# A change to a kernel

A Trainium2 kernel in raw Bass. Each change is traced through the code before it is run; then its result is given, and at the end why.

## The inputs

From the reference program:

~~~python
kernel_name = 'mk_adj_preln_d4_adj_r2_b0b21a'
~~~

The reference program's inputs, by name, type and shape:

~~~text
x: float32 [32, 256, 256]
adj: int32 [256, 256]
L0_gnn_W: float32 [256, 512]
L0_gnn_b: float32 [256]
L1_gnn_W: float32 [256, 256]
L1_gnn_a_src: float32 [256]
L1_gnn_a_dst: float32 [256]
L2_gnn_Wq: float32 [256, 256]
L2_gnn_bq: float32 [256]
L2_gnn_Wk: float32 [256, 256]
L2_gnn_bk: float32 [256]
L2_gnn_Wv: float32 [256, 256]
L2_gnn_bv: float32 [256]
L2_gnn_Wo: float32 [256, 256]
L2_gnn_bo: float32 [256]
L3_gnn_W_heads: float32 [4, 256, 256]
L3_gnn_a_heads: float32 [4, 512]
L3_gnn_W_out: float32 [1024, 256]
L3_gnn_a_out: float32 [512]
L3_gnn_w1: float32 [256, 256]
L3_gnn_b1: float32 [256]
L3_gnn_w2: float32 [256, 256]
L3_gnn_b2: float32 [256]
L3_gnn_ln_gamma: float32 [256]
L3_gnn_ln_beta: float32 [256]
~~~

## The kernel

This version passes the check below. Parts that the changes do not touch are left out, as marked.

~~~python
import concourse.bass as bass
from concourse import mybir
from contextlib import ExitStack
def adj_preln_kernel(nc, x, adj, adj_t, L0_W_t, L0_b, L1_W, L1_a_src, L1_a_dst,
                     Wq_t, bq, Wk_t, bk, Wv_t, bv, Wo_t, bo,
                     W_heads, a_heads, W_out, a_out, w1, b1, w2, b2, gamma, beta, out):
    F32, F32R = mybir.dt.float32, mybir.dt.float32r
    F16, BF16, I32 = mybir.dt.float16, mybir.dt.bfloat16, mybir.dt.int32
    ALU, ACT, AX = mybir.AluOpType, mybir.ActivationFunctionType, mybir.AxisListType
    B, N, D = x.shape
    P = 128
    C = N // P
    assert N == D == 2 * P
    HQ = 8
    DH = D // HQ
    HG = W_heads.shape[0]
# ... lines 17 to 19 left out
    SLOPE = [0.2] + [0.01] * (HG + 1)
    GOUT = HG + 1
    WC = D + 2
    VC = 3 * DH + 1
    BANK = 512
    PARTS = ((0, 0), (0, 1), (1, 0))
    XB, XI, PT = 4, 2, 2
    ctx = ExitStack()
    with ctx:
        def sb(name, shape, dt=F32):
            return ctx.enter_context(nc.sbuf_tensor(name, shape, dt))
        def sem(name):
            return ctx.enter_context(nc.semaphore(name))
        w0 = sb("w0", [P, 2, 2 * C, D], F32R)
        w1g = sb("w1g", [P, 2, C, WC], F32R)
        wq = sb("wq", [P, 2, C, D], F32R)
# ... lines 36 to 42 stand in the diff
        at = sb("at", [P, 2, C, N], F32R)
        maskp = sb("maskp", [P, C, N])
        mask3p = sb("mask3p", [P, C, N])
        deg = sb("deg", [P, C])
        has = sb("has", [P, C])
        degb = sb("degb", [P, C, D])
        bo_nan = sb("bo_nan", [P, C, D])
# ... lines 50 to 57 left out
        ident = sb("ident", [P, P])
# ... lines 59 to 74 left out
        cx = sb("cx", [P, C, D])
        hT3 = sb("hT3", [P, 2, C, N], F32R)
        whs = [sb(f"whs{k}", [P, 2, C, D], F32R) for k in range(HG)]
        tb3 = [sb(f"tb3{k}", [P, C, N]) for k in range(2)]
        ea3 = [sb(f"ea3{k}", [P, C, N]) for k in range(2)]
        eb3 = sb("eb3", [P, C, N])
        pT3 = [sb(f"pT3{k}", [P, 2, C, N], F32R) for k in range(PT)]
# ... lines 82 to 106 stand in the diff
            return ps[:, k * BANK:(k + 1) * BANK].rearrange("p (c n) -> p c n", c=2)
        def wh1_banks():
            return ps[:, BX1 * BANK:(BX1 + 2) * BANK].rearrange("p (c n) -> p c n", c=2)
        def f(t):
            return t.bitcast(F32)
        def wh_parts(g):
            return wp1 if g == 0 else whs[(g - 1) % HG]
# ... lines 114 to 117 left out
        def tb(g):
            return tb1 if g == 0 else tb3[g % 2]
        def ea(g):
            return ea1 if g == 0 else ea3[g % 2]
        def eb(g):
            return eb1 if g == 0 else eb3
        def pT(g):
# ... lines 125 to 130 stand in the diff
        loaded = [sem(f"loaded{k}") for k in range(XI)]
        lent = [t[:] for t in (lg[0], lg[1], pb[0], pb[1], cx, rb, fu, ea3[0], ea3[1], eb3, tb3[0], tb3[1], tb1, ea1, eb1)]
        adj_i, adjt_i, adj_f, adjt_f, linked = lent[-5:]
        NST = len(lent)
        products = rb5, fu5
        def halves(w, k):
            return w[k * D:(k + 1) * D, :].rearrange("(c p) n -> p c n", p=P)
# ... lines 138 to 145 left out
        NU = len(units)
# ... lines 147 to 155 left out
        staged = [sem(f"staged{k}") for k in range((NU + 1) // 2)]
        vectors_in = sem("vectors_in")
        small = sem("small")
        adj_in = sem("adj_in")
        split_hi = sem("split_hi")
        split_lo = {False: sem("split_lo_scored"), True: sem("split_lo_plain")}
        adjacency_made = sem("adjacency_made")
# ... lines 163 to 169 stand in the diff
            @block.sync
            def _(sp):
                def load(n):
                    if NST - 5 <= n < NST:
                        sp.wait_ge(adjacency_made, 1)
                    if n >= NST:
                        is_plain = units[n - NST][2] is None
                        sp.wait_ge(split_lo[is_plain],
                                   sum((g is None) == is_plain for _, _, g in units[:n - NST + 1]))
                    sp.dma_start(stage[n], units[n][0]).then_inc(staged[n // 2], 16)
                sp.dma_start(adj_i.bitcast(I32), adj.rearrange("(c p) n -> p c n", p=P)).then_inc(adj_in, 16)
                sp.dma_start(adjt_i.bitcast(I32), adj_t.rearrange("(c p) n -> p c n", p=P)).then_inc(adj_in, 16)
                for n in range(4):
                    load(n)
                sp.dma_start(aout_b[:, 0, :], bcast(a_out[0:D])).then_inc(vectors_in, 16)
                sp.dma_start(aout_b[:, 1, :], bcast(a_out[D:2 * D])).then_inc(vectors_in, 16)
                for k, (a, b) in enumerate(avecs):
                    sp.dma_start(avec[k][:, 0, :], bcast(a)).then_inc(vectors_in, 16)
                    sp.dma_start(avec[k][:, 1, :], bcast(b)).then_inc(vectors_in, 16)
                sp.dma_start(degb[:, 0, :], bcast(L0_b)).then_inc(vectors_in, 16)
                sp.dma_start(bo_nan[:, 0, :], bcast(bo)).then_inc(vectors_in, 16)
                for n in range(4, NST - 5):
                    load(n)
                for dst, v in ((bv_b, bv), (b2_b, b2), (gamma_b, gamma), (beta_b, beta)):
                    sp.dma_start(dst[:], bcast(v)).then_inc(small, 16)
                for dst, v in ((bq_c, bq), (bk_c, bk), (b1_c, b1)):
                    with nc.allow_non_contiguous_dma(reason="bias columns, once"):
                        sp.dma_start(dst[:], column(v)).then_inc(small, 16)
                for u in range(XI):
                    sp.dma_start(xin[u][:], x[u].rearrange("(c p) d -> p c d", p=P)).then_inc(first_x, 16)
# ... lines 200 to 222 left out
            def _(dve):
                step = 0
                def chain(ins):
                    nonlocal step
                    step += 1
                    ins.then_inc(made, 1)
                    dve.wait_ge(made, step)
# ... lines 230 to 246 left out
                for n, (_, dst, g) in enumerate(units):
                    if g is None:
                        continue
                    dve.wait_ge(staged[n // 2], all_staged(n))
                    for c in range(C):
                        for k in range(2):
# ... lines 253 to 269 stand in the diff
            a("stats", n, VE, 0.68, ago("rows", n) if n < 4 else ago("final"), *src)
            a("aggr", n, VE, 0.19, ("stats", n))
            a("var", n, VE, 0.11, ("aggr", n))
            a("inv_std", n, PO, 0.78, ("var", n))
        def transposed(a, t, *src):
            a("rows_T", t, TE, 0.44, *src)
            a("rows_hi", t, SC, 0.5, ("rows_T", t))
            a("rows_lo", t, VE, 0.6, ("rows_hi", t))
        def product(a, name, k, early, late):
            a(name + "_hi_part", k, TE, 0.93, *early)
# ... lines 280 to 288 stand in the diff
            a("biases", g, VE, 0.2, ("leaky_top", g))
            for c in range(C):
                a("exps", C * g + c, SC, 0.8, ("biases", g),
                  ("larger", C * (g - 1) + c) if g > 1 else ago("larger", C * (GOUT if g else 0) + c),
                  ("probs_T", g - 2) if g > 2 else ago("probs_T", (0, HG + 1, HG)[g]))
                a("larger", C * g + c, VE, 0.36, ("exps", C * g + c))
# ... lines 295 to 297 left out
        def attended(a, g, bank_free, out_free):
            a("probs_T", g, TE, 0.44, ("scale", g) if g else ("larger", C - 1), *bank_free)
            a("probs_hi", g, SC, 0.5, ("probs_T", g), ("attend", g - PT) if g > PT else ago("ffn2") if g else None)
            a("probs_lo", g, VE, 0.6, ("probs_hi", g))
            if 1 <= g <= HG:
                a("attend", g, TE, 1.4, ("probs_lo", g), ("wh_lo", g), *out_free)
            else:
                product(a, "attend", g, (("probs_hi", g), ("wh_lo", g)) + out_free, (("probs_lo", g),))
# ... lines 306 to 334 left out
        def layer_2(a):
# ... lines 336 to 353 left out
            for h in range(HQ):
# ... lines 355 to 361 left out
                if h % 2:
                    a("gather", h // 2, VE, 0.6, ("values", h), ("normal", h // 2 - 1))
                    a("normal", h // 2, VE, 0.27, ("gather", h // 2))
            transposed(a, TR_CTX, ("normal", HQ // 2 - 1))
            product(a, "wo", 0, (("rows_hi", TR_CTX),), (("rows_lo", TR_CTX),))
            a("x3", 0, VE, 0.6, ("wo", 0), ("x_bo", 0))
        def layer_3(a):
# ... lines 369 to 384 stand in the diff
                product(a, "join", g, (("hid_hi", g), ago("y")), (("hid_lo", g),))
            g = GOUT
            a("cols", g, VE, 1.4, ("join", HG))
            a("spread", g, TE, 0.45, ("cols", g))
            weights(a, g, tuple(("exps", C * (g - 2) + c) for c in range(C)))
            softmax(a, g)
# ... lines 391 to 405 left out
        def arrange():
# ... lines 407 to 409 left out
                def a(name, k, engine, cost, *after):
                    names[name, k] = dict(step=(name, k, u), engine=engine, cost=cost, rest=0.0, ready=0.0, then=[],
                                          after=[p for p in after if p] + [(name, k - 1), ago(name, k)])
# ... lines 413 to 439 left out
            while ready:
                start, st = min(((max(free[st["engine"]], st["ready"]), st) for st in ready),
                                key=lambda of: (round(of[0] / GRAIN), -of[1]["rest"]))
# ... lines 443 to 450 left out
            assert len(order) == len(todo)
            return order
        GRAIN, LEAN = 0.1, 15.0
        def of(u, k, n):
            return u * n + k + 1
        TR_CTX, TR_HEADS, TR_OUT = 3, 4, 5
# ... lines 457 to 463 stand in the diff
            return (hT1, hT1, hT2, hT2, hT3, hT5)[t]
        LN_TR = (0, 1, 2, TR_HEADS)
        def head(g, u):
            return u + 1 if g == 0 else of(u, g - 1, GOUT)
        def head_chunk(g, c, u):
            return C * (head(g, u) - 1) + c + 1
        def each(name, n):
            return [sem(f"{name}{k}") for k in range(n)]
        def gat(name):
            pair = each(name, 2)
            return lambda g: pair[min(g, 1)]
        rows_ready, rows_T, rows_hi, rows_lo = (each(n, 6) for n in ("rows_ready", "rows_T", "rows_hi", "rows_lo"))
        var_ready, rstd_ready = each("var_ready", 5), each("rstd_ready", 5)
        deg_ready, bo_ready, beta_ready = sem("deg_ready"), sem("bo_ready"), sem("beta_ready")
# ... lines 478 to 484 stand in the diff
        elu_relu, elu_exp, elu_done = sem("elu_relu"), sem("elu_exp"), sem("elu_done")
        hid_hi, hid_lo, joined = sem("hid_hi"), sem("hid_lo"), sem("joined")
        v_done, q_done, k_done = sem("v_done"), sem("q_done"), sem("k_done")
        q_full, q_hi, q_lo = sem("q_full"), sem("q_hi"), sem("q_lo")
        k_full, k_hi, k_lo = sem("k_full"), sem("k_hi"), sem("k_lo")
        v_full, v_a, v_r, v_b, v_c = (sem(n) for n in ("v_full", "v_a", "v_r", "v_b", "v_c"))
        s_done, min_ready, p_done, p_turned = (sem(n) for n in ("s_done", "min_ready", "p_done", "p_turned"))
        pT16_hi, pT16_lo, o_done, o_used = (sem(n) for n in ("pT16_hi", "pT16_lo", "o_done", "o_used"))
        wo_done = sem("wo_done")
        f1_done, f1_full, f1_hi, f1_lo, f2_done = (sem(n) for n in ("f1_done", "f1_full", "f1_hi", "f1_lo", "f2_done"))
        ob_ready, y_done = sem("ob_ready"), sem("y_done")
        vstep = sem("vstep")
        def batch(t, b):
            return t[b].rearrange("(c p) d -> p c d", p=P)
        def run_steps(block, order):
            @block.sync
            def _(sp):
                def load(_, u):
                    if u >= XI:
                        sp.wait_ge(rows_ready[0], u - XI + 1)
                        sp.wait_ge(deg_ready, u - XI + 1)
                        sp.dma_start(xin[u % XI][:], batch(x, u)).then_inc(loaded[u % XI], 16)
# ... lines 507 to 515 stand in the diff
            @block.gpsimd
            def _(pool):
                def inverse_std(n, u):
                    pool.wait_ge(var_ready[n], u + 1)
                    pool.tensor_tensor(rstd[n][:], ve[n][:], pow_half[:], ALU.pow).then_inc(rstd_ready[n], 1)
                def x_deg(_, u):
                    if u >= XI:
# ... lines 523 to 526 left out
                def scale(g, u):
                    if g >= GOUT:
                        return
                    pool.wait_ge(sum_ready, head(g, u))
# ... lines 531 to 534 left out
                def low_of_q(_, u):
                    pool.wait_ge(q_hi, u + 1)
                    pool.tensor_tensor(qp[:, 1], lg[1][:], f(qp[:, 0]), ALU.subtract).then_inc(q_lo, 1)
                def value_rest(_, u):
                    pool.wait_ge(v_a, u + 1)
                    pool.tensor_tensor(pb[0][:], lg[0][:], v_part(0), ALU.subtract).then_inc(v_r, 1)
                def value_third(_, u):
                    pool.wait_ge(v_b, u + 1)
                    pool.tensor_tensor(v_part(2), as_heads(pb[0]), v_part(1), ALU.subtract).then_inc(v_c, 1)
                def x_bo(_, u):
                    pool.wait_ge(rows_ready[2], u + 1)
# ... lines 546 to 551 left out
                def low_of_hidden(g, u):
# ... lines 553 to 555 left out
                    pool.tensor_tensor(hid[g % 2][:, 1], fu[:], f(hid[g % 2][:, 0]), ALU.subtract).then_inc(hid_lo, 1)
                def out_b2(_, u):
                    pool.wait_ge(rows_T[TR_OUT], u + 1)
# ... lines 559 to 561 left out
                program = dict(inv_std=inverse_std, x_deg=x_deg, scale=scale, q_lo=low_of_q, v_r=value_rest,
# ... lines 563 to 567 left out
            def _(act):
                def high_of_rows(t, u):
                    act.wait_ge(rows_T[t], u + 1)
                    if t == 0 and u:
                        act.wait_ge(wh_done(0), u)
                    act.activation(rows_parts(t)[:, 0], bank(rows_bank(t)),
                                   ACT.Relu if t in LN_TR else ACT.Copy).then_inc(rows_hi[t], 1)
                def high_of_mj(_, u):
                    act.wait_ge(mj_done, u + 1)
                    act.activation(wp1[:, 0], bank(BY1), ACT.Copy).then_inc(mj_hi, 1)
                def high_of_weights(g, u):
                    if g == 0:
                        act.wait_ge(cols_ready(0), u + 1)
                    elif g < GOUT:
                        act.wait_ge(wh_done(g), of(u, g - 1, HG))
                    else:
# ... lines 584 to 593 stand in the diff
                    if g > 1:
                        act.wait_ge(larger_done(g), head_chunk(g - 1, c, u))
                    elif u:
                        act.wait_ge(larger_done(g), head_chunk(g and GOUT, c, u - 1))
                    if g > 2:
                        act.wait_ge(pT_done(g), head(g - 2, u))
                    elif u:
                        act.wait_ge(pT_done(g), head((0, HG + 1, HG)[g], u - 1))
                    act.activation(ea(g)[:, c, :], tb(g)[:, c, :], ACT.Exp, bias=bias1[g][:, c:c + 1], scale=-1.0)
                    act.activation(eb(g)[:, c, :], tb(g)[:, c, :], ACT.Exp, bias=bias2[g][:, c:c + 1],
                                   scale=-SLOPE[g]).then_inc(exp_done(g), 1)
                def scale_last(g, u):
                    if g < GOUT:
                        return
                    act.wait_ge(sum_ready, head(g, u))
# ... lines 609 to 611 left out
                def high_of_attention(g, u):
                    act.wait_ge(pT_done(g), head(g, u))
                    if g > PT:
                        act.wait_ge(pv_done(g), head(g - PT, u))
                    elif g % PT == HG % PT and g and u:
                        act.wait_ge(f2_done, u)
                    act.activation(pT(g)[:, 0], bank(probs_bank(g)), ACT.Copy).then_inc(pT_hi(g), 1)
                def relu_of_negated(g, u):
                    act.wait_ge(pv_done(g), head(g, u))
                    act.activation(rb[:], bank(BY), ACT.Relu, scale=-1.0).then_inc(elu_relu, 1)
                def elu_exponential(g, u):
                    act.wait_ge(elu_relu, head(g, u))
                    act.activation(rb[:], rb[:], ACT.Exp, scale=-1.0).then_inc(elu_exp, 1)
# ... lines 625 to 635 left out
                def value_first(_, u):
                    act.wait_ge(v_full, u + 1)
                    act.activation(v_part(0), as_heads(lg[0]), ACT.Copy).then_inc(v_a, 1)
                def value_second(_, u):
                    act.wait_ge(v_r, u + 1)
                    act.activation(v_part(1), as_heads(pb[0]), ACT.Copy).then_inc(v_b, 1)
# ... lines 642 to 651 left out
                def high_of_turned(h, u):
# ... lines 653 to 655 left out
                    act.activation(pT16[h % 2][:, 0], bank(BB), ACT.Copy).then_inc(pT16_hi, 1)
                def high_of_hidden(g, u):
                    act.wait_ge(elu_done, of(u, g - 1, HG))
                    if g > 2:
                        act.wait_ge(joined, of(u, g - 3, HG))
                    act.activation(hid[g % 2][:, 0], fu[:], ACT.Copy).then_inc(hid_hi, 1)
                def whole_ffn(_, u):
                    act.wait_ge(f1_done, u + 1)
                    for c in range(C):
                        act.activation(rb5[:, c, :], bank(BJ)[:, c, :], ACT.Relu,
                                       bias=b1_c[:, c:c + 1]).then_inc(f1_full, 1)
# ... lines 667 to 673 stand in the diff
                               f1_full=whole_ffn, f1_hi=high_of_ffn)
                for name, k, u in order:
                    if name in program:
                        program[name](k, u)
            @block.tensor
            def _(pe):
                LEFT_FRESH = {False: ((0, 0), (0, 1)), True: ((1, 0),), None: PARTS}
                RIGHT_FRESH = {False: ((0, 0), (1, 0)), True: ((0, 1),), None: PARTS}
                def product(dst, lhs, rhs, terms, passes, low, opens=True, closes=True):
                    n = 0
                    for t in range(terms):
                        for a, b in passes[low]:
                            n += 1
                            last = pe.matmul(dst, lhs(a, t), rhs(b, t), start=(not low and opens and n == 1),
                                             stop=(low is not False and closes
                                                   and n == terms * len(passes[low])))
                    return last
                def blk(k):
                    return slice(k * P, (k + 1) * P)
                def one_bank(c, low):
                    return (low is None or c == 0), (low is None or c == C - 1)
                def rows_from(k, src, w, low):
                    for c in range(C):
                        last = product(bank(k)[:, c, :], lambda a, t: src[:, a, t, blk(c)],
                                       lambda b, t: w[:, b, t, :], C, LEFT_FRESH, low, *one_bank(c, low))
                    return last
# ... lines 700 to 704 left out
                def transpose_to(k, src):
                    for kc in range(C):
                        for c in range(C):
                            last = pe.transpose(bank(k)[:, kc, blk(c)], src[:, c, blk(kc)], ident[:])
                    return last
                def transpose_rows(t, u):
                    pe.wait_ge(rows_ready[t], u + 1)
                    if t == 1:
# ... lines 713 to 727 stand in the diff
                        pe.wait_ge(rows_hi[0], u + 1)
                        if u:
                            pe.wait_ge(x2_done, u)
                        rows_from(BY1, hT1, w0[:, :, C:2 * C, :], low)
                    else:
                        pe.wait_ge(rows_lo[0], u + 1)
                        rows_from(BY1, hT1, w0[:, :, C:2 * C, :], low).then_inc(mj_done, 1)
                def layer0_own(_, u):
                    pe.wait_ge(rows_lo[0], u + 1)
                    rows_from(BX1, hT1, w0[:, :, 0:C, :], None).then_inc(mi_done, 1)
                def layer0_sum(_, u):
                    pe.wait_ge(mj_lo, u + 1)
                    columns_from(BY1, wp1, at, None).then_inc(amj_done, 1)
                def spread_targets(g, u, low):
                    if low:
                        pe.wait_ge(rows_lo[1], u + 1)
                    else:
                        pe.wait_ge(rows_hi[1], u + 1)
                    last = product(bank(BY1)[:, 0, :], lambda a, t: w1g[:, a, t, D + 1:WC].broadcast_to([P, P]),
# ... lines 747 to 761 stand in the diff
                    for c in range(C):
                        last = pe.matmul(bank(BX)[:, 0, blk(c)], colso[:, 1, c:c + 1].broadcast_to([P, P]),
                                         ident[:], start=True, stop=True)
                    last.then_inc(dbc_done(g), 1)
                def first_weights(_, u):
                    pe.wait_ge(rows_lo[1], u + 1)
                    product(wh1_banks()[:, 0, 0:WC], lambda a, t: hT1[:, a, t, blk(0)],
                            lambda b, t: w1g[:, b, t, :], C, LEFT_FRESH, None)
                def second_weights(_, u):
# ... lines 771 to 788 stand in the diff
                    else:
                        pe.wait_ge(larger_done(0), head_chunk(0, C - 1, u))
# ... lines 791 to 797 stand in the diff
                        pe.wait_ge(tmin_done(g), head(g, u))
                    transpose_to(probs_bank(g), ea(g)).then_inc(pT_done(g), 1)
                def attend_in_head(g, u):
# ... lines 801 to 807 stand in the diff
                def attend_in_rows(g, u, low):
                    if not low:
                        pe.wait_ge(pT_hi(g), head(g, u))
                        pe.wait_ge(wh_lo(g), head(g, u))
                        if g:
                            pe.wait_ge(elu_done, of(u, HG - 1, HG))
                    else:
                        pe.wait_ge(pT_lo(g), head(g, u))
# ... lines 816 to 832 left out
                def value(_, u, low):
                    if not low:
                        pe.wait_ge(rows_hi[2], u + 1)
# ... lines 836 to 850 left out
                def key(_, u):
                    pe.wait_ge(rows_lo[2], u + 1)
                    columns_from(BA, hT2, wk, None).then_inc(k_done, 1)
                def scores(h, u):
# ... lines 855 to 870 left out
                def values(h, u):
# ... lines 872 to 876 left out
                    for c in range(C):
                        at0 = BV * BANK + ((h % 2) * C + c) * VC
# ... lines 879 to 882 left out
                def context_out(_, u, low):
                    if not low:
                        pe.wait_ge(rows_hi[TR_CTX], u + 1)
                        rows_from(BA, hT2, wo, low)
                    else:
                        pe.wait_ge(rows_lo[TR_CTX], u + 1)
                        rows_from(BA, hT2, wo, low).then_inc(wo_done, 1)
                def ffn_in(_, u, low):
                    if not low:
                        pe.wait_ge(rows_hi[TR_OUT], u + 1)
                        columns_from(BJ, hT5, wf1, low)
                    else:
                        pe.wait_ge(rows_lo[TR_OUT], u + 1)
                        columns_from(BJ, hT5, wf1, low).then_inc(f1_done, 1)
                def ffn_out(_, u, low):
                    if not low:
                        pe.wait_ge(f1_hi, u + 1)
                        rows_from(BJ, f1p, wf2, low)
                    else:
# ... lines 902 to 912 stand in the diff
                for name, k, u in order:
                    if name in program:
# ... lines 915 to 921 stand in the diff
            @block.vector
            def _(dve):
                marks = {}
                count = [0]
                def mark(ins, key):
                    count[0] += 1
                    ins.then_inc(vstep, 1)
                    marks[key] = count[0]
                def after(key):
                    if key in marks:
                        dve.wait_ge(vstep, marks[key])
                def norm_src(n, u):
                    return xin[u % XI] if n == 0 else fu5 if n == 4 else xs[u % XB]
                def stats_of(n, u):
# ... lines 936 to 941 left out
                    if u:
                        dve.wait_ge(rows_ready[row_of(n)] if n < 4 else x_final, u)
# ... lines 944 to 968 left out
                def low_of_rows(t, u):
                    dve.wait_ge(rows_hi[t], u + 1)
                    src = bank(rows_bank(t))
                    dst, hi = rows_parts(t)[:, 1], f(rows_parts(t)[:, 0])
                    if t in LN_TR:
                        ins = dve.scalar_tensor_tensor(out=dst, in0=src, scalar=0.0, in1=hi,
                                                       op0=ALU.max, op1=ALU.subtract)
                    else:
                        ins = dve.tensor_tensor(dst, src, hi, ALU.subtract)
# ... lines 978 to 1003 left out
                def x_plus_context(_, u):
                    dve.wait_ge(wo_done, u + 1)
                    dve.wait_ge(bo_ready, u + 1)
                    xu = xs[u % XB]
                    dve.tensor_tensor(xu[:], xu[:], bank(BA), ALU.add).then_inc(x3_done, 1)
                def source_and_target_columns(g, u):
                    if g == 0:
                        dve.wait_ge(wh_done(0), u + 1)
# ... lines 1012 to 1018 stand in the diff
                        for k in (1, 0):
                            for c in range(C):
                                last = dve.tensor_tensor_reduce(
                                    out=(ea3[0], eb3)[k][:, c, :], in0=bank(BJ)[:, c, :], in1=aout_b[:, k, :],
                                    scale=1.0 - 2.0 * k, scalar=0.0, op0=ALU.mult, op1=ALU.add,
                                    accum_out=colso[:, k, c:c + 1])
# ... lines 1025 to 1040 stand in the diff
                            scalar=3.0e38, op0=ALU.add, op1=ALU.min, accum_out=dmin[g][:, c:c + 1])
                    last.then_inc(tmin_done(g), 1)
                def top_logit(g, u):
                    dve.wait_ge(tmin_done(g), head(g, u))
                    if 1 <= g <= HG:
                        dve.wait_ge(s_cols_ready, u + 1)
                    else:
                        dve.wait_ge(cols_ready(g), u + 1)
                    mark(dve.tensor_tensor(zz[g][:], source_cols(g), dmin[g][:], ALU.subtract), ("zz", g))
# ... lines 1050 to 1053 left out
                def exp_biases(g, u):
                    after(("mm", g))
                    dve.tensor_tensor(bias1[g][:], source_cols(g), mm[g][:], ALU.subtract)
                    dve.scalar_tensor_tensor(out=bias2[g][:], in0=source_cols(g), scalar=SLOPE[g], in1=mm[g][:],
                                             op0=ALU.mult, op1=ALU.subtract).then_inc(bias_ready(g), 1)
                def larger_branch(k, u):
                    g, c = k // C, k % C
                    dve.wait_ge(exp_done(g), head_chunk(g, c, u))
                    dve.scalar_tensor_tensor(out=ea(g)[:, c, :], in0=ea(g)[:, c, :], scalar=1.0,
                                             in1=eb(g)[:, c, :], op0=ALU.mult, op1=ALU.max,
                                             accum_out=psums[g][:, c:c + 1]).then_inc(larger_done(g), 1)
                def inverse_sums(g, u):
                    dve.wait_ge(larger_done(g), head_chunk(g, C - 1, u))
                    if g:
                        dve.reciprocal(rs[g][:], psums[g][:]).then_inc(sum_ready, 1)
# ... lines 1069 to 1071 left out
                        mark(dve.tensor_tensor(rs[0][:], rs[0][:], has[:], ALU.mult), ("rs", 0))
# ... lines 1073 to 1076 left out
                def elu(g, u):
# ... lines 1078 to 1102 left out
                def score_minimum(h, u):
# ... lines 1104 to 1108 left out
                    for c in range(C):
                        last = dve.tensor_tensor_reduce(
                            out=lg[h % 2][:, c, :], in0=bank(BA)[:, c, :], in1=maskp[:, c, :],
                            scale=1.0, scalar=3.0e38, op0=ALU.add, op1=ALU.min,
                            accum_out=hmin[h % 2][:, c:c + 1])
# ... lines 1114 to 1162 left out
                program = dict(stats=stats_of, aggr=aggregate, var=variance, rows=norm_rows, rows_lo=low_of_rows,
                               mj_lo=low_of_mj, x_mi=x_plus_own, x1=x_plus_neighbours,
                               cols=source_and_target_columns, wh_lo=low_of_weights, tmin=masked_minimum, top=top_logit,
                               leaky_top=leaky_top, biases=exp_biases, larger=larger_branch, inv_sum=inverse_sums,
                               probs_lo=low_of_attention, elu=elu, x2=x_plus_attention, hid_lo=low_of_last_head,
# ... lines 1168 to 1200 left out
~~~

## The check

Each version is built for the chip and then run in the instruction-level simulator with its race detector on. The run must end, and the outputs must be finite and agree with the reference within bounds. A version can fail by a data race, a semaphore race, a deadlock, NaN or inf, wrong values, a read of memory that it has not written, or a refusal by the build. The simulator fills memory that was never written with NaN and refuses most reads of bytes that still belong to an earlier tile.

## Change 1, to the kernel above

~~~diff
--- before.py
+++ after.py
@@ -36,7 +36,8 @@
         wk = sb("wk", [P, 2, C, D], F32R)
         wv = sb("wv", [P, 2, C, D], F32R)
         wo = sb("wo", [P, 2, C, D], F32R)
-        wh = sb("wh", [P, 2, HG * C, WC], F32R)
+        wh = sb("wh", [P, 2, HG * C, D], F32R)
+        wst = sb("wst", [P, 2, C, P], F32R)
         wout = sb("wout", [P, 2, HG * C, D], F32R)
         wf1 = sb("wf1", [P, 2, C, D], F32R)
         wf2 = sb("wf2", [P, 2, C, D], F32R)
@@ -82,25 +83,27 @@
         rb = sb("rb", [P, C, N])
         fu = sb("fu", [P, C, N])
         hid = [sb(f"hid{k}", [P, 2, C, N], F32R) for k in range(2)]
-        hT5 = sb("hT5", [P, 2, C, N], F32R)
+        hT5 = whs[HG - 1]
+        tbc = sb("tbc", [P, HG, N])
+        st_rows = tb3[1][:, 0, :]
+        t_dram = nc.dram_tensor("t_dram", (2, HG, N), F32).ap()
         rb5 = sb("rb5", [P, C, N])
         f1p = pT3[HG % PT]
         fu5 = sb("fu5", [P, C, D])
-        def by_layer(name, shape):
-            return [sb(f"{name}{g}", shape) for g in range(HG + 2)]
+        def columns_of(name, n):
+            t = sb(name, [P, n * C])
+            return [t[:, C * k:C * k + C] for k in range(n)]
         cols0 = sb("cols0", [P, C])
         cols3 = sb("cols3", [P, C, HG])
         colso = sb("colso", [P, 2, C])
-        dmin, zz, mm = by_layer("dmin", [P, C]), by_layer("zz", [P, C]), by_layer("mm", [P, C])
-        bias1, bias2 = by_layer("bias1", [P, C]), by_layer("bias2", [P, C])
-        psums, rs = by_layer("psums", [P, C]), by_layer("rs", [P, C])
+        dmin, zz, mm, bias1, bias2, psums, rs = (columns_of(n, HG + 2) for n in ("dmin", "zz", "mm", "bias1", "bias2",
+                                                                            "psums", "rs"))
         hmin = [sb(f"hmin{k}", [P, C]) for k in range(2)]
         rden = sb("rden", [P, 2 * C])
         NORMS = range(5)
         stats = [sb(f"stats{n}", [P, C, 6]) for n in NORMS]
         mv = [sb(f"mv{n}", [P, C, 2]) for n in NORMS]
-        ve = [sb(f"ve{n}", [P, C]) for n in NORMS]
-        rstd = [sb(f"rstd{n}", [P, C]) for n in NORMS]
+        ve, rstd = columns_of("ve", 5), columns_of("rstd", 5)
         ps = ctx.enter_context(nc.psum_tensor("ps", [P, 8 * BANK], F32))
         BX1, BY1, BA, BB, BV, BJ, BX, BY = range(8)
         def bank(k):
@@ -125,6 +128,8 @@
             return pT1 if g == 0 else pT3[g % PT]
         def probs_bank(g):
             return BX if g else BX1
+        def weights_bank(g):
+            return BJ if g == GOUT else BX if g % 2 else BY
         def source_cols(g):
             return cols0[:] if g == 0 else cols3[:, :, g - 1] if g < GOUT else colso[:, 0, :]
         stored = [sem(f"stored{k}") for k in range(XB)]
@@ -163,7 +168,7 @@
         made = sem("made")
         pooled = sem("pooled")
         first_x = sem("first_x")
-        wcol = sb("wcol", [P, NU, C, 2])
+        wcol = sb("wcol", [P, HG + 1, C, 2])
         def all_staged(n):
             return 32 if n | 1 < NU else 16
         with nc.Block() as block:
@@ -253,17 +258,24 @@
                             last = dve.tensor_tensor_reduce(
                                 out=products[k][:, c, :], in0=stage[n][:, c, :], in1=avec[g][:, k, :],
                                 scale=1.0 - 2.0 * k, scalar=0.0, op0=ALU.mult, op1=ALU.add,
-                                accum_out=wcol[:, n, c, k:k + 1])
+                                accum_out=wcol[:, g, c, k:k + 1])
                     chain(last)
                     dve.wait_ge(split_hi, n + 1)
                     dve.tensor_tensor(dst[:, 1, :, 0:D], stage[n], f(dst[:, 0, :, 0:D]), ALU.subtract)\
                         .then_inc(split_lo[False], 1)
-                    chain(dve.tensor_copy(dst[:, 0, :, D:WC], wcol[:, n, :, :]))
-                    chain(dve.tensor_tensor(dst[:, 1, :, D:WC], wcol[:, n, :, :], f(dst[:, 0, :, D:WC]),
-                                            ALU.subtract))
+                    if g == 0:
+                        chain(dve.tensor_copy(dst[:, 0, :, D:WC], wcol[:, g, :, :]))
+                        chain(dve.tensor_tensor(dst[:, 1, :, D:WC], wcol[:, g, :, :], f(dst[:, 0, :, D:WC]),
+                                                ALU.subtract))
+                        continue
+                    for m, k in ((0, 1), (1, 0)):
+                        at0 = slice(DH * (g - 1) + m, DH * g if m else DH * (g - 1) + 1)
+                        col = wcol[:, g, :, k:k + 1].broadcast_to([P, C, DH - 1 if m else 1])
+                        chain(dve.tensor_copy(wst[:, 0, :, at0], col))
+                        chain(dve.tensor_tensor(wst[:, 1, :, at0], col, f(wst[:, 0, :, at0]), ALU.subtract))
         TE, SC, VE, PO, SY = range(5)
-        HOP = ((0.0, 0.2, 0.2, 0.2, 0.2), (0.22, 0.15, 0.15, 0.17, 0.2), (0.25, 0.13, 0.13, 0.16, 0.2),
-               (0.16, 0.07, 0.06, 0.1, 0.2), (2.5, 2.5, 2.5, 2.5, 0.0))
+        HOP = ((0.0, 0.2, 0.2, 0.2, 5.0), (0.22, 0.15, 0.15, 0.17, 0.2), (0.25, 0.13, 0.13, 0.16, 5.0),
+               (0.16, 0.07, 0.06, 0.1, 5.0), (3.5, 3.5, 3.5, 3.5, 0.0))
         def ago(name, k=0, batches=1):
             return name, k, batches
         def norm_chain(a, n, *src):
@@ -280,9 +292,9 @@
             a(name, k, TE, 0.47, (name + "_hi_part", k), *late)
         def weights(a, g, tmin_after):
             a("wh_hi", g, SC, 0.5, ("wh", g) if 1 <= g <= HG else ("cols", g), ago("attend", g),
-              ago("attend", GOUT) if g == 1 else None, ("attend", 1) if g == GOUT else None)
+              ago("attend", GOUT) if g == 1 else ago("ffn1") if g == HG else None, ("attend", 1) if g == GOUT else None)
             a("wh_lo", g, VE, 0.6, ("wh_hi", g))
-            a("tmin", g, VE, 0.69, ("spread", g), *tmin_after)
+            a("tmin", g, VE, 0.69, ("spread", g if not 1 <= g <= HG else 1), *tmin_after)
         def softmax(a, g):
             a("top", g, VE, 0.14, ("tmin", g), ("cols", 1 if 1 <= g <= HG else g))
             a("leaky_top", g, VE, 0.14, ("top", g))
@@ -369,16 +381,17 @@
             norm_chain(a, 3, ("x3", 0))
             a("rows", 3, VE, 0.65, ("inv_std", 3), *(ago("exps", C * HG + c) for c in range(C)))
             a("x_beta", 0, PO, 1.37, ("rows", 3))
-            transposed(a, TR_HEADS, ("rows", 3), ago("rows_lo", TR_OUT))
-            a("s_cols", 0, TE, 1.0, ("rows_lo", TR_HEADS))
+            transposed(a, TR_HEADS, ("rows", 3), ago("probs_lo", GOUT))
+            a("st_rows", 0, TE, 0.7, ("rows_lo", TR_HEADS))
+            a("st_out", 0, SC, 0.3, ("st_rows", 0), *(ago("exps", C * GOUT + c) for c in range(C)))
+            a("spread", 1, SY, 2.5, ("st_out", 0), ago("tmin", HG))
+            a("s_cols", 0, TE, 0.22, ("st_out", 0))
             a("cols", 1, VE, 0.12, ("s_cols", 0))
             for g in range(1, HG + 1):
-                a("spread", g, TE, 0.7, ("s_cols", 0), ("tmin", g - 1) if g > 1 else ago("elu", GOUT))
-                a("wh", g, TE, 1.4, ("wh_lo", g - 1) if g > 1 else ("cols", 1))
-                weights(a, g, tuple(("exps", C * (g - 2) + c) if g > 2 else ago("exps", C * (GOUT if g == 1 else HG) + c)
-                                    for c in range(C)))
+                a("wh", g, TE, 1.4, ("wh_lo", g - 2) if g > 2 else ("cols", 1) if g == 1 else ago("rows_lo", TR_OUT))
+                weights(a, g, tuple(("exps", C * (g - 2) + c) for c in range(C)) if g > 2 else (("cols", 1),))
                 softmax(a, g)
-                attended(a, g, (("wh_lo", HG), ("probs_lo", g - 1)), (("elu", g - 1), ("tmin", HG)))
+                attended(a, g, (("wh_lo", HG - 1), ("probs_lo", g - 1)), (("elu", g - 1), ("wh_lo", HG)))
                 elu_of(a, g)
                 a("hid_hi", g, SC, 0.54, ("elu", g), ("join", g - 2) if g > 2 else ago("join", HG - 2 + g))
                 a("hid_lo", g, *((VE, 0.7) if g == HG else (PO, 1.25)), ("hid_hi", g))
@@ -457,7 +470,7 @@
         def row_of(n):
             return TR_HEADS if n == 3 else n
         def rows_bank(t):
-            return (BX1, BX1, BA, BB, BX, BX)[t]
+            return (BX1, BX1, BA, BB, BX, BY)[t]
         def rows_src(t):
             return (tb1, tb1, cx, cx, tb3[0], fu5)[t]
         def rows_parts(t):
@@ -478,7 +491,9 @@
         mj_done, mi_done, mj_hi, mj_lo, amj_done = (sem(n) for n in ("mj_done", "mi_done", "mj_hi", "mj_lo", "amj_done"))
         x_own, x2_done, x3_done, x_final = sem("x_own"), sem("x2_done"), sem("x3_done"), sem("x_final")
         wh_done, cols_ready, wh_hi, wh_lo = gat("wh_done"), gat("cols_ready"), gat("wh_hi"), gat("wh_lo")
-        s_cols_done, s_cols_ready = sem("s_cols_done"), sem("s_cols_ready")
+        st_done, st_out = sem("st_done"), sem("st_out")
+        s_cols_done, s_cols_ready, t_stored, t_spread = (
+            sem(n) for n in ("s_cols_done", "s_cols_ready", "t_stored", "t_spread"))
         dbc_done, tmin_done, bias_ready, exp_done = gat("dbc_done"), gat("tmin_done"), gat("bias_ready"), gat("exp_done")
         larger_done, sum_ready, prob_ready = gat("larger_done"), sem("sum_ready"), sem("prob_ready")
         pT_done, pT_hi, pT_lo, pv_done = gat("pT_done"), gat("pT_hi"), gat("pT_lo"), gat("pv_done")
@@ -507,9 +522,17 @@
                 def store(_, u):
                     sp.wait_ge(x_final, u + 1)
                     sp.dma_start(batch(out, u), xs[u % XB][:]).then_inc(stored[u % XB], 16)
-                program = dict(load=load, store=store)
+                def spread(_, u):
+                    sp.wait_ge(st_out, u + 1)
+                    if u:
+                        sp.wait_ge(tmin_done(1), head(HG, u - 1))
+                    for g in range(HG):
+                        sp.dma_start(t_dram[u % 2, g:g + 1, :], st_rows[DH * g:DH * g + 1, :]).then_inc(t_stored, 16)
+                    sp.wait_ge(t_stored, 16 * HG * (u + 1))
+                    sp.dma_start(tbc[:], t_dram[u % 2:u % 2 + 1].broadcast_to([P, HG, N])).then_inc(t_spread, 16)
+                program = dict(load=load, store=store, spread=spread)
                 for name, k, u in order:
-                    if name in program:
+                    if name in program and (name != "spread" or k == 1):
                         program[name](k, u)
                 for k in range(XB):
                     sp.wait_ge(stored[k], 16 * (B // XB))
@@ -584,10 +607,17 @@
                         act.wait_ge(cols_ready(g), u + 1)
                     if 1 <= g <= HG and u:
                         act.wait_ge(pv_done(g), head(GOUT if g == 1 else g, u - 1))
+                        if g == HG:
+                            act.wait_ge(f1_done, u)
                     if g == GOUT:
                         act.wait_ge(pv_done(1), head(1, u))
-                    src = wh1_banks()[:, :, 0:D] if g == 0 else bank(BX if g < GOUT else BJ)
+                    src = wh1_banks()[:, :, 0:D] if g == 0 else bank(weights_bank(g))
                     act.activation(wh_parts(g)[:, 0], src, ACT.Copy).then_inc(wh_hi(g), 1)
+                def copy_of_rows(_, u):
+                    act.wait_ge(st_done, u + 1)
+                    if u:
+                        act.wait_ge(exp_done(1), head_chunk(GOUT, C - 1, u - 1))
+                    act.activation(st_rows, bank(BX)[:, 0, :], ACT.Copy).then_inc(st_out, 1)
                 def exps(k, u):
                     g, c = k // C, k % C
                     act.wait_ge(bias_ready(g), head(g, u))
@@ -667,7 +697,7 @@
                 def high_of_ffn(_, u):
                     act.wait_ge(f1_full, C * (u + 1))
                     act.activation(f1p[:, 0], rb5[:], ACT.Copy).then_inc(f1_hi, 1)
-                program = dict(rows_hi=high_of_rows, mj_hi=high_of_mj, wh_hi=high_of_weights, exps=exps, scale=scale_last,
+                program = dict(rows_hi=high_of_rows, mj_hi=high_of_mj, st_out=copy_of_rows, wh_hi=high_of_weights, exps=exps, scale=scale_last,
                                probs_hi=high_of_attention, elu_relu=relu_of_negated, elu_exp=elu_exponential,
                                q_hi=high_of_q, k_full=whole_k, k_hi=high_of_k, v_a=value_first, v_b=value_second,
                                s_exp=softmax_exp, pT16_hi=high_of_turned, hid_hi=high_of_hidden,
@@ -713,15 +743,13 @@
                         pe.wait_ge(x_own, u + 1)
                     elif t == TR_CTX:
                         pe.wait_ge(pT16_lo, of(u, HQ - 1, HQ))
-                    elif t == TR_OUT:
-                        pe.wait_ge(pT_lo(GOUT), head(GOUT, u))
                     elif u:
                         if t == 0:
                             pe.wait_ge(pT_lo(0), u)
                         elif t == 2:
                             pe.wait_ge(x3_done, u)
-                        else:
-                            pe.wait_ge(rows_lo[TR_OUT], u)
+                        elif t == TR_HEADS:
+                            pe.wait_ge(pT_lo(GOUT), head(GOUT, u - 1))
                     transpose_to(rows_bank(t), rows_src(t)).then_inc(rows_T[t], 1)
                 def layer0_neighbours(_, u, low):
                     if not low:
@@ -747,15 +775,6 @@
                                    lambda b, t: hT1[:, b, t, :], C, RIGHT_FRESH, low)
                     if low:
                         last.then_inc(dbc_done(0), 1)
-                def spread_head_targets(g, u):
-                    pe.wait_ge(rows_lo[TR_HEADS], u + 1)
-                    if g > 1:
-                        pe.wait_ge(tmin_done(g), head(g - 1, u))
-                    elif u:
-                        pe.wait_ge(rows_ready[TR_OUT], u)
-                    product(bank(BY)[:, 0, :],
-                            lambda a, t: wh[:, a, C * (g - 1) + t, D + 1:WC].broadcast_to([P, P]),
-                            lambda b, t: hT3[:, b, t, :], C, RIGHT_FRESH, None).then_inc(dbc_done(g), 1)
                 def spread_output_targets(g, u):
                     pe.wait_ge(cols_ready(g), u + 1)
                     pe.wait_ge(pT_lo(g), head(HG, u))
@@ -771,18 +790,23 @@
                     pe.wait_ge(tmin_done(0), u + 1)
                     product(wh1_banks()[:, 1, 0:WC], lambda a, t: hT1[:, a, t, blk(1)],
                             lambda b, t: w1g[:, b, t, :], C, LEFT_FRESH, None).then_inc(wh_done(0), 1)
+                def score_rows(_, u):
+                    pe.wait_ge(rows_lo[TR_HEADS], u + 1)
+                    product(bank(BX)[:, 0, :], lambda a, t: wst[:, a, t, :], lambda b, t: hT3[:, b, t, :],
+                            C, RIGHT_FRESH, None).then_inc(st_done, 1)
                 def source_columns(_, u):
-                    pe.wait_ge(rows_lo[TR_HEADS], u + 1)
-                    for c in range(C):
-                        last = product(bank(BX)[:, 0, c * HG:(c + 1) * HG], lambda a, t: hT3[:, a, t, blk(c)],
-                                       lambda b, t: wh[:, b, t::C, D], C, LEFT_FRESH, None)
+                    pe.wait_ge(st_out, u + 1)
+                    for c in range(C):
+                        last = pe.transpose(bank(BX)[:, 1, blk(c)], st_rows[:, blk(c)], ident[:])
                     last.then_inc(s_cols_done, 1)
                 def head_weights(g, u):
                     if g == 1:
                         pe.wait_ge(s_cols_ready, u + 1)
-                    else:
-                        pe.wait_ge(wh_lo(g), head(g - 1, u))
-                    rows_from(BX, hT3, wh[:, :, C * (g - 1):C * g, 0:D], None).then_inc(wh_done(g), 1)
+                    elif g > 2:
+                        pe.wait_ge(wh_lo(g), head(g - 2, u))
+                    elif u:
+                        pe.wait_ge(rows_lo[TR_OUT], u)
+                    rows_from(weights_bank(g), hT3, wh[:, :, C * (g - 1):C * g, :], None).then_inc(wh_done(g), 1)
                 def transpose_attention(g, u):
                     if g:
                         pe.wait_ge(prob_ready, head(g, u))
@@ -791,7 +815,7 @@
                         pe.wait_ge(cols_ready(0), u + 1)
                         pe.wait_ge(wh_lo(0), u + 1)
                     if g == 1:
-                        pe.wait_ge(wh_lo(g), head(HG, u))
+                        pe.wait_ge(wh_lo(g), head(HG - 1, u))
                     elif 1 < g <= HG:
                         pe.wait_ge(pT_lo(g), head(g - 1, u))
                     elif g:
@@ -801,7 +825,7 @@
                     pe.wait_ge(pT_lo(g), head(g, u))
                     pe.wait_ge(wh_lo(g), head(g, u))
                     if g == 1:
-                        pe.wait_ge(tmin_done(g), head(HG, u))
+                        pe.wait_ge(wh_lo(g), head(HG, u))
                     else:
                         pe.wait_ge(elu_done, of(u, g - 2, HG))
                     columns_from(BY, pT(g), wh_parts(g), None).then_inc(pv_done(g), 1)
@@ -902,11 +926,10 @@
                         pe.wait_ge(f1_lo, u + 1)
                         rows_from(BJ, f1p, wf2, low).then_inc(f2_done, 1)
                 program = dict(rows_T=transpose_rows, mi=layer0_own, amj=layer0_sum, wh_first=first_weights,
-                               s_cols=source_columns, probs_T=transpose_attention, k=key, scores=scores,
+                               st_rows=score_rows, s_cols=source_columns, probs_T=transpose_attention, k=key, scores=scores,
                                p_T=transpose_probs, values=values)
                 of_some = {("spread", GOUT): spread_output_targets, ("wh", 0): second_weights}
                 of_some.update({("attend", g): attend_in_head for g in range(1, HG + 1)})
-                of_some.update({("spread", g): spread_head_targets for g in range(1, HG + 1)})
                 of_some.update({("wh", g): head_weights for g in range(1, HG + 1)})
                 in_two = dict(mj=layer0_neighbours, join=join_head, spread=spread_targets, attend=attend_in_rows,
                               v=value, q=query, wo=context_out, ffn1=ffn_in, ffn2=ffn_out)
@@ -915,7 +938,7 @@
                         program[name](k, u)
                     elif (name, k) in of_some:
                         of_some[name, k](k, u)
-                    elif name in in_two:
+                    elif name in in_two and (name, k) != ("spread", 1):
                         in_two[name](k, u, True)
                     elif name.removesuffix("_hi_part") in in_two:
                         in_two[name.removesuffix("_hi_part")](k, u, False)
@@ -1012,7 +1035,7 @@
                         dve.tensor_copy(cols0[:], wh1_banks()[:, :, D]).then_inc(cols_ready(0), 1)
                     elif g == 1:
                         dve.wait_ge(s_cols_done, u + 1)
-                        dve.tensor_copy(cols3[:], bank(BX)[:, 0, 0:C * HG].rearrange("p (c g) -> p c g", c=C))\
+                        dve.tensor_copy(cols3[:], bank(BX)[:, 1, 1::DH].rearrange("p (c g) -> p c g", c=C))\
                             .then_inc(s_cols_ready, 1)
                     else:
                         dve.wait_ge(joined, of(u, HG - 1, HG))
@@ -1025,16 +1048,19 @@
                         last.then_inc(cols_ready(g), 1)
                 def low_of_weights(g, u):
                     dve.wait_ge(wh_hi(g), head(g, u))
-                    src = wh1_banks()[:, :, 0:D] if g == 0 else bank(BX if g < GOUT else BJ)
+                    src = wh1_banks()[:, :, 0:D] if g == 0 else bank(weights_bank(g))
                     dve.tensor_tensor(wh_parts(g)[:, 1], src, f(wh_parts(g)[:, 0]), ALU.subtract).then_inc(wh_lo(g), 1)
                 def masked_minimum(g, u):
                     m = maskp if g == 0 else mask3p
-                    dve.wait_ge(dbc_done(g), head(g, u))
+                    if 1 <= g <= HG:
+                        dve.wait_ge(t_spread, 16 * (u + 1))
+                    else:
+                        dve.wait_ge(dbc_done(g), u + 1)
                     if g > 2:
                         dve.wait_ge(exp_done(g), head_chunk(g - 2, C - 1, u))
-                    elif g and u:
-                        dve.wait_ge(exp_done(g), head_chunk(GOUT if g == 1 else HG, C - 1, u - 1))
-                    src = bank(BY1)[:, 0, :] if g == 0 else bank(BY)[:, 0, :] if g < GOUT else bank(BX)[:, 0, :]
+                    elif g:
+                        dve.wait_ge(s_cols_ready, u + 1)
+                    src = bank(BY1)[:, 0, :] if g == 0 else tbc[:, g - 1, :] if g < GOUT else bank(BX)[:, 0, :]
                     for c in range(C):
                         last = dve.tensor_tensor_reduce(
                             out=tb(g)[:, c, :], in0=src, in1=m[:, c, :], scale=1.0,
~~~

### Trace

1. The hunks in order.
 - Buffers: `wh` loses two columns. New `wst`, `tbc`, DRAM `t_dram`. `st_rows` aliases `tb3[1]`, `hT5` aliases `whs[HG - 1]`. Small columns are packed by `columns_of`.
 - `weights_bank`: BX for odd heads, BY for even, BJ for GOUT.
 - `wcol` is indexed by g. `wst` is filled in setup.
 - Costs: HOP, `wh_hi`, `tmin` and the layer 3 steps `st_rows`, `st_out`, `spread` 1, `s_cols`, `wh`. `rows_bank(TR_OUT)` becomes BY.
 - Semaphores: `st_done`, `st_out`, `t_stored`, `t_spread`.
 - Sync: new `spread`, with filter `k == 1`.
 - ACT: `f1_done` wait in `wh_hi`; new `copy_of_rows`.
 - PE: changed transpose waits, `spread_head_targets` removed, `score_rows` added, `source_columns` by transpose, new bank waits, dispatch condition `(name, k) != ("spread", 1)`.
 - DVE: `cols3` source, `masked_minimum` waits and source.

2. Head count. `bank(BX)[:, 1, 1::DH]` with N = 256 and DH = 32 gives 8 elements, viewed as C = 2 by HG, so HG = 4 and GOUT = 5. `wst` needs HG * 32 = 128 columns, which equals P.

3. Is every column of `wst` written? For g = 1, m = 0 fills column 0 with the k = 1 value, m = 1 fills 1..31 with the k = 0 value. For g = 4 the slices are 96 and 97..127. Both parts are written through `chain`, each waiting on the previous. Row 32(g-1) of the product is the target row and rows 32(g-1)+1..+31 are source rows. After the transpose, column 1 + 32j is a source row, as `1::DH` reads. Values agree.

4. `st_rows` life. ACT writes `tb3[1][:, 0, :]` after `st_done` and, for u > 0, `exp_done(1)` at head_chunk(5, 1, u-1), which covers the last reader of tb3[1] (g = 5). Readers are four DMAs and two transposes. `tmin` 1 overwrites it after `t_spread >= 16 * (u + 1)`, issued after `t_stored`, and `s_cols_ready >= u + 1`, which follows the transposes. Closed. `tmin` 2 overwrites tb3[0], the source of the TR_HEADS transpose, and the same `s_cols_ready` wait covers it.

5. DMA counts. Per batch four DMAs add 64 to `t_stored`; the wait at u = 0 is 64, at u = 1 is 128, always the full total issued so far. The Trainium skill's DMA page warns that several DMAs on one semaphore can satisfy an intermediate count early; here only the total is waited for. `t_spread` has one DMA per batch, and the next is issued only after `tmin_done(1)` at (u-1)*5+4, hence after the previous read. This also protects `tbc` and `t_dram[u % 2]`. Closed.

6. `dbc_done(1)` now rises only in `spread_output_targets`, once a batch; `dbc_done(g), u + 1` matches for g = 5, and for g = 0 head is also u + 1. Closed.

7. BX and BY. TR_HEADS in BX waits `pT_lo(GOUT)` of u-1. `score_rows` waits `rows_lo[TR_HEADS]`; transposes into BX half 1 wait `st_out`. wh 1 in BX waits `s_cols_ready`; wh 2 in BY waits `rows_lo[TR_OUT]` of u-1; wh 3 waits `wh_lo` of head 1, wh 4 that of head 2. probs_T 1 waits head 3, attend 1 head 4. The bank users shown are ordered.

8. `hT5` = whs[3] = wh_parts(4). Its write follows `rows_T[TR_OUT]`, on PE after the attends, which start and complete in program order. The next `wh_hi` 4 waits `f1_done, u`. Closed.

9. Space. Added: tbc 4,096 B and wst 2,048 B; removed: hT5 4,096 B, 128 B of wh, 192 B of `wcol`, plus packed columns. The growth is small and the total cannot be formed from the printed lines.

10. The PE dispatch, for the step `("spread", 1, u)` that the schedule now carries for sync. `name in program`: "spread" is not there. `(name, k) in of_some`: it holds ("spread", 5) but no longer ("spread", 1). The third test, `name in in_two and (name, k) != ("spread", 1)`, is false. Does the chain end there? The fourth is `elif name.removesuffix("_hi_part") in in_two`. `"spread".removesuffix("_hi_part")` is still "spread", and `in_two` has `spread=spread_targets`. So the fourth branch runs `in_two["spread"](1, u, False)`.

11. What that emits: `spread_targets(1, u, False)` waits `rows_hi[1], u + 1`, long met in layer 3, then `product(bank(BY1)[:, 0, :], ... w1g ... hT1, ..., RIGHT_FRESH, low)`. With low False the passes are (0,0),(1,0) over two terms: four matmuls, the first `start=True`, none with stop, no increment. They read hT1's high part and overwrite 256 columns of BY1. The call is missing every wait for the current owner of BY1 or hT1.

12. Is BY1 idle then? For the same batch, yes: PE has waited for layer 3's rows, which follow `x2`, the last read of BY1. For a later batch u', layers 0 and 1 use BX1 and BY1 while layer 3 uses BX, BY and BJ. The first transpose of u' waits only `pT_lo(0), u'` plus its input rows, so it may precede layer 3 of u. Separate banks, two `xin`, four `xs` and `ago` edges all serve that overlap.

13. Cases inside the overlap. After `rows_T[0]` of u', ACT writes hT1 under `rows_hi[0]`, waiting `rows_T[0]` and `wh_done(0)`; the extra read of hT1 on PE is ordered with neither. After mj, ACT (`mj_hi`) and DVE (`mj_lo`) read BY1 while the extra matmuls write it. After amj, x1 reads it; after spread 0, `tmin` 0 reads it; after `second_weights`, `wh_hi` 0 and `wh_lo` 0 read it. Nothing ties those reads to the extra write; the Trainium skill's PSUM page says a TensorE write and a ScalarE or VectorE access of one bank and quadrant must be guarded. Between mj's two halves the extra start breaks the open partial sum.

14. When is it harmless? The race at least is avoided where step ("spread", 1, u) falls on PE before `rows_T[0]` of u' and after PE has waited behind `x2` of the earlier batch, for every u. The body of `arrange` that fixes the phase is partly left out, so this cannot be excluded.

15. Weighing. The new buffers, counts and bank hand-overs close. The stray `spread_targets` call is certain to be emitted; a race from it needs layers 0 or 1 of a later batch in flight, which the split of banks is built for. Most positions in that span give an unordered access to BY1 or hT1, fewer only break an open partial sum. Forecast: the race detector reports a data race, with wrong values second and a lucky quiet phase the way to pass.

Verdict before the run: it fails with a data race (chance of passing: 24 in 100).

### Result

The version failed with a data race.

~~~text
PsumBankConflict: PSUM bank conflict (core 0): PE WRITE(ps) and the earlier Activation READ(ps) both use PSUM bank 1, partitions 0-31, and nothing orders them: the earlier instruction is Activation instruction #79 and engine PE is only synchronized with Activation instructions through #78.
Prior Instruction I-2272 : ACT Activation wait:S[cols_ready0]>=3 out=[dt.float32r@wp1_set:[[1024, 128], [1, 512]]] in=[dt.float32@ps_set:[[4096, 128], [512, 2], [1, 256]], 0, 1, 0] func=ActivationFunctionType.Copy  update:S[wh_hi0]++1
Current Instruction I-9566 :  PE Matmult wait:S[rows_hi1]>=1 out=[dt.float32@ps_set+512:[[4096, 128], [1, 256]]] in=[dt.float32r@hT1_set:[[1024, 128], [1, 256]], dt.float32r@w1g_set+257:[[1032, 128], [0, 128]]] start_tensor_calc=True stop_tensor_calc=False tile_size=(128, 128) tile_position=(0, 0) 
~~~

## Trying a fix

Steps 10 to 13 found it. I-9566 is the stray `spread_targets(1, 0, False)`: `rows_hi1` >= 1, w1g from column 257. I-2272 is `wh_hi` 0 of batch 2 (`cols_ready0` >= 3) reading bank 1, BY1. The fourth dispatch branch must also refuse ("spread", 1).

~~~diff
--- before.py
+++ after.py
@@ -941,5 +941,5 @@
                     elif name in in_two and (name, k) != ("spread", 1):
                         in_two[name](k, u, True)
-                    elif name.removesuffix("_hi_part") in in_two:
+                    elif name.removesuffix("_hi_part") in in_two and (name, k) != ("spread", 1):
                         in_two[name.removesuffix("_hi_part")](k, u, False)
             @block.vector
~~~

With both branches refusing ("spread", 1), the tensor engine emits nothing for that step, and the sync engine alone runs it. Steps ("spread", 0), ("spread", GOUT) and the real `_hi_part` steps keep their branches. The stray matmuls raised no semaphore, so no count changes, and no space is added. The risk is a second fault hidden behind this one, in the aliases `st_rows` and `hT5` or in left-out lines; the printed hand-overs close, so a pass is likely. Chance of passing: 83 in 100.

The patched version passed the check.

The run confirms that the stray call alone made the earlier version fail, and that the hand-overs closed in steps 4 to 8 hold in the check; the patched version was not run on a chip. It cures the fault: the matmuls are no longer emitted, and no order is added or overlap given up.

## Why change 1 failed

The rule is the one on the Trainium skill's PSUM page: two engines on one bank and quadrant must be semaphore-guarded. Before the change `of_some` held every head's `spread` step, so the lookup ended there, in `spread_head_targets`, which wrote BY behind its own waits. BY1 was left to steps with their own hand-overs. On a chip an actual overlap would raise `PSUM_COLLISION` and return wrong data; not run.

The trace in hindsight. The trace's forecast was right. Step 10 decided it by following the dispatch past the excluded branch; step 13 named `wh_hi` 0 among the exposed readers, the pair the message reports. Step 6 holds too: `spread_targets` raises `dbc_done(0)` only under `if low:`, and the stray call has `low` False. The result settles step 14's doubt: the stray write of batch u = 0 met the third batch's read. Step 14 rested on the left-out body of `arrange`. Step 9 left the space total unformed; the patched version allocates the same buffers and passes.

To carry over. When a change moves a named step to another engine and excludes it from one branch of a dispatch chain, follow that name through every later branch, since a fallback such as `removesuffix` may still match it.
